# A change to a kernel

A Trainium2 kernel in raw Bass for eight cores. Each change is traced through the code before it is run; then its result is given, and at the end why.

## The inputs

From the reference program:

~~~python
kernel_name = 'mk_conv_preact_d2_conv_nchw256_b1e158'
_drawn_inputs = setup_inputs
def setup_inputs(seed: int = 0):
    np.random.seed(seed)
    _w = jnp.asarray
    def _rec_inputs():
        import jax
        import jax.numpy as jnp
        _gk = jax.random.key(seed)
        x = -0.000125 + 0.9999 * jax.random.normal(jax.random.fold_in(_gk, 1), (8, 256, 128, 128), jnp.float32)
        return x
    x = _rec_inputs()
    def _L0_conv_setup():
        import jax, jax.numpy as jnp
        import numpy as np
        HEADS = 4
        DIM_HEAD = 32
        EPS = 1e-05
        key = jax.random.key(seed)
        ks = jax.random.split(key, 4)
        B, dim, H, W = (8, 256, 128, 128)
        hidden = HEADS * DIM_HEAD
        x = jax.random.normal(ks[0], (B, dim, H, W), dtype=jnp.float32)
        qkv_w = jax.random.normal(ks[1], (3 * hidden, dim), dtype=jnp.float32) * (1.0 / np.sqrt(dim))
        conv_w = jax.random.normal(ks[2], (dim, hidden), dtype=jnp.float32) * (1.0 / np.sqrt(hidden))
        conv_b = jax.random.normal(ks[3], (dim,), dtype=jnp.float32) * 0.01
        gamma = jnp.ones((dim,), dtype=jnp.float32)
        beta = jnp.zeros((dim,), dtype=jnp.float32)
        return {'x': x, 'qkv_w': qkv_w, 'conv_w': conv_w, 'conv_b': conv_b, 'gamma': gamma, 'beta': beta}
    _L0_conv_all = _L0_conv_setup()
    _L0_conv_in = {k: v for k, v in _L0_conv_all.items() if k in ('qkv_w', 'conv_w', 'conv_b', 'gamma', 'beta', )}
    del _L0_conv_all
    def _L1_conv_setup():
        import jax, jax.numpy as jnp
        import numpy as np
        key = jax.random.key(seed)
        k1, k2, k3, k4 = jax.random.split(key, 4)
        B, C, O, H, W = (32, 256, 256, 56, 56)
        HID = max(C // 16, 8)
        x = jax.random.normal(k1, (B, C, H, W), dtype=jnp.float32)
        w_conv = jax.random.normal(k2, (O, C, 1, 1), dtype=jnp.float32) / np.sqrt(C)
        w_se1 = jax.random.normal(k3, (HID, C), dtype=jnp.float32) / np.sqrt(C)
        w_se_out = jax.random.normal(k4, (O * C, HID), dtype=jnp.float32) / np.sqrt(HID)
        return {'x': x, 'w_conv': w_conv, 'w_se1': w_se1, 'w_se_out': w_se_out}
    _L1_conv_all = _L1_conv_setup()
    _L1_conv_in = {k: v for k, v in _L1_conv_all.items() if k in ('w_conv', 'w_se1', 'w_se_out', )}
    del _L1_conv_all
    return {
        "x": x,
        "L0_conv_qkv_w": _L0_conv_in["qkv_w"],
        "L0_conv_conv_w": _L0_conv_in["conv_w"],
        "L0_conv_conv_b": _L0_conv_in["conv_b"],
        "L0_conv_gamma": _L0_conv_in["gamma"],
        "L0_conv_beta": _L0_conv_in["beta"],
        "L1_conv_w_conv": _L1_conv_in["w_conv"],
        "L1_conv_w_se1": _L1_conv_in["w_se1"],
        "L1_conv_w_se_out": _L1_conv_in["w_se_out"],
    }
def setup_inputs(seed=0):
    import zlib
    import numpy as np
    out = dict(_drawn_inputs(seed))
    spreads = {'L0_conv_gamma': (1.0, 0.6), 'L0_conv_beta': (0.0, 0.1)}
    factors = {'L0_conv_qkv_w': 8.0, 'L0_conv_conv_w': 8.0, 'L0_conv_conv_b': 8.0}
    for name, (base, spread) in spreads.items():
        noise = np.random.default_rng([zlib.crc32(name.encode()), seed]).standard_normal(out[name].shape)
        drawn = base * np.exp(spread * noise) if base else spread * noise
        out[name] = jnp.asarray(drawn.astype(out[name].dtype))
    for name, factor in factors.items():
        out[name] = (out[name] * factor).astype(out[name].dtype)
    return out
~~~

## The kernel

This version passes the check below. Parts that the changes do not touch are left out, as marked.

~~~python
import concourse.bass as bass
from concourse import mybir
from contextlib import ExitStack
F32 = mybir.dt.float32
F32R = mybir.dt.float32r
ALU = mybir.AluOpType
ACT = mybir.ActivationFunctionType
AXX = mybir.AxisListType.X
P = 128
HEADS, DH = 4, 32
HID = HEADS * DH
GC = 8
T = 512
NT = T // P
EPS = 1e-5
BIG = 3.0e38
PARTS = ((0, 0), (0, 1), (1, 0))
TERMS_PE = 8
def block_program(nc, x, x_tok, qkv_t, conv_t, vecs_in, w1_t, se1_t, se_w, out):
    NCH = x.shape[0]
    NH = x.shape[2]
    N = NCH * T
    C = NH * P
    J = se1_t.shape[2]
    S1C = C + 2
    TERMS_DVE = J - TERMS_PE
    PAIRS = NCH // 2
    pieces = [(c, 2) for c in range(0, NCH - 8, 2)] + [(c, 1) for c in range(NCH - 8, NCH - 1)]
    q_dram = nc.dram_tensor("q_dram", (NCH, P, T), F32, kind="Internal").ap()
    se_dram = nc.dram_tensor("se_dram", (P, J, C), F32, kind="Internal").ap()
    ctx = ExitStack()
    with ctx:
        def sb(name, shape, dtype=F32):
            return ctx.enter_context(nc.sbuf_tensor(name, shape, dtype))
        def sem(name):
            return ctx.enter_context(nc.semaphore(name))
        x_sb = sb("x_sb", [P, NCH, NH, T])
# ... lines 38 to 43 left out
        WB = wT[:, :, 0:C]
        wqk = sb("wqk", [P, 2, NH, 2 * HID], F32R)
        MThl = wqk[:, :, :, :].rearrange("p s h o -> p (s h o)")[:, 0:2 * C].rearrange("p (s c) -> p s c", s=2)
# ... lines 47 to 50 left out
        work = sb("work", [P, 8 * T])
# ... lines 52 to 56 left out
        e_hl = sb("e_hl", [P, NT, 2, P], F32R)
        WS = e_hl[:, :, :, :].rearrange("p t s c -> p (t s c)").rearrange("p (s h o) -> p s h o", s=2, h=NH)
        xhl = sb("xhl", [P, 2, 2, NH, T], F32R)
        qhl = sb("qhl", [P, 2, 2 * T], F32R)
        qhl_tok = qhl[:, :, :].rearrange("p u (t s c) -> p u t s c", t=NT, s=2)
        x1_first = qhl[:, :, :].rearrange("p u n -> p (u n)").rearrange("p (s h n) -> p s h n", s=2, h=NH)
        xt = sb("xt", [P, 2, NT * C])
        xt_v = xt[:, :, :].rearrange("p u (t c) -> p u t c", t=NT)
        xt_hl = sb("xt_hl", [P, NT, S1C + C], F32R)
        ql = [xt[:, :, :].rearrange("p u c -> p (u c)")[:, n * T:(n + 1) * T] for n in range(4)]
        qm = sb("qm", [P, NT * HEADS])
        qsum = sb("qsum", [P, NT * HEADS])
        negk = sb("negk", [P, 1])
        negmax = sb("negmax", [P, 2])
        alpha = sb("alpha", [P, 2])
        acc = sb("acc", [P, S1C])
# ... lines 73 to 77 left out
        MT = sb("MT", [P, C])
# ... lines 79 to 89 left out
        qs = bn_rest[:, 0:NCH]
        qinv = bn_rest[:, NCH:NCH + 2 * NT * HEADS].rearrange("p (u a) -> p u a", u=2)
        hid = convT[:, 0:4 * J].rearrange("p (s j) -> p s j", s=4)
        se1R = convT[:, 4 * J:(4 + NH) * J].rearrange("p (h j) -> p h j", h=NH)
        sq = convT[:, (4 + NH) * J:(4 + NH) * J + NH * PAIRS].rearrange("p (h c) -> p h c", h=NH)
        xt_flat = xt_hl[:, :, :].rearrange("p t c -> p (t c)")
        q_parts = [WS[:, :, :, :].rearrange("p s h o -> p s (h o)")]
        q_parts += [qhl[:, u, :].rearrange("p (s n) -> p s n", s=2) for u in range(2)]
        q_parts += [xt_flat[:, 0:2 * T].rearrange("p (s n) -> p s n", s=2)]
        NQB = len(q_parts)
        scratch = xt_flat[:, 2 * T:4 * T].rearrange("p (c n) -> p c n", c=2)
        se_sb = [xhl[:, :, :, :, :].rearrange("p u s h n -> p (u s h n)").bitcast(F32).rearrange("p (j o) -> p j o", j=J),
                 work[:, :].rearrange("p (j o) -> p j o", j=J)]
        diag = [xt[:, :, :].rearrange("p u c -> p (u c)")[:, n * P:(n + 1) * P] for n in range(TERMS_PE)]
        PS = ctx.enter_context(nc.psum_tensor("PS", [P, 8, T], F32))
        ps_k = [PS[:, 0, :], PS[:, 7, :]]
        ps_qc, ps_qt, ps_eT, ps_qT = PS[:, 1, :], PS[:, 2, :], PS[:, 3, :], PS[:, 4, :]
        ps_S, ps_gram = PS[:, 5, 0:S1C], PS[:, 6, 0:2 * HID]
        ring = [PS[:, 0, :], PS[:, 7, :], PS[:, 1, :], PS[:, 2, :]]
        ps_sT, ps_ctx = [PS[:, 3, 0:P], PS[:, 2, 0:P]], PS[:, 3, C:C + P]
        ps_mt, ps_gm = PS[:, 5, 0:C], PS[:, 3, 0:C]
        ps_wb = [PS[:, 5, 0:C], PS[:, 6, 0:C]]
        ps_gmean, ps_gvar, ps_const = (PS[:, 4, n:n + NH] for n in (0, 8, 16))
        ps_hid = PS[:, 4, 32:32 + J]
        ps_ymean, ps_yvar = PS[:, 4, 64:64 + NH], PS[:, 4, 72:72 + NH]
# ... lines 115 to 118 left out
        se_bounced, se_in = sem("se_bounced"), [sem(f"se_in{h}") for h in range(NH)]
# ... lines 120 to 127 left out
        eT_ps, eh_ready, el_ready, S_ps, acc_done = (sem(n) for n in ("eT_ps", "eh_ready", "el_ready", "S_ps", "acc_done"))
        xth_ready, xtl_ready = sem("xth_ready"), sem("xtl_ready")
        qc_ps, qc_sb, qt_ps, q_shift = (sem(n) for n in ("qc_ps", "qc_sb", "qt_ps", "q_shift"))
        q_exp, q_inv, qn_ready, qh_ready, ql_ready = (sem(n) for n in ("q_exp", "q_inv", "qn_ready", "qh_ready", "ql_ready"))
        qT_ps, qT_sb, gram_ps = sem("qT_ps"), sem("qT_sb"), sem("gram_ps")
        q_st = [sem(f"q_st{u}") for u in range(2)]
        sT_ps, sT_act, sT_dve, ctx_ps, ctxm_ready, mt_ps = (
            sem(n) for n in ("sT_ps", "sT_act", "sT_dve", "ctx_ps", "ctxm_ready", "mt_ps"))
        mth_ready, mtl_ready, mt_ready = (sem(n) for n in ("mth_ready", "mtl_ready", "mt_ready"))
        gram_ready, mu_ready, gm_ps, ymean_ps, pz_ready, yvar_ps, yvar_ready, ydev_ready = (
            sem(n) for n in ("gram_ready", "mu_ready", "gm_ps", "ymean_ps", "pz_ready", "yvar_ps", "yvar_ready", "ydev_ready"))
        q_in = [sem(f"q_in{n}") for n in range(4)]
        mixh_dve, mixh_act, mixl_ready = sem("mixh_dve"), sem("mixh_act"), sem("mixl_ready")
        ring_full, ring_used, sq_done = sem("ring_full"), sem("ring_used"), sem("sq_done")
        mean1_ready, gmean1_ps, var1_ready, gvar1_ps, gvar1_ready, dev1_ready = (
            sem(n) for n in ("mean1_ready", "gmean1_ps", "var1_ready", "gvar1_ps", "gvar1_ready", "dev1_ready"))
        se1r_ready, hidden_ps, hidden_exp, hid_ready = (sem(n) for n in ("se1r_ready", "hidden_ps", "hidden_exp", "hid_ready"))
        diag_ready, wb_step, wb_ps, wb_ready, wsh_ready, ws_ready, const_ps = (
            sem(n) for n in ("diag_ready", "wb_step", "wb_ps", "wb_ready", "wsh_ready", "ws_ready", "const_ps"))
        x1h_ready, x1l_pool, x1l_dve, x1_used = (sem(n) for n in ("x1h_ready", "x1l_pool", "x1l_dve", "x1_used"))
        stored = sem("stored")
        SE_PIECES = 4
        SE_IN = 16 * SE_PIECES
        MIXED = NH * NCH
        block = ctx.enter_context(nc.Block())
        def mix_high_ready(engine, n):
            engine.wait_ge(q_in[n % 4], 16 * (n // 4 + 1))
            if n >= NQB:
                engine.wait_ge(ring_full, NH * (n - NQB + 1))
            elif n in (1, 2):
                engine.wait_ge(gram_ps, NCH - 2 + n)
            else:
                engine.wait_ge(S_ps, NCH)
        @block.sync
        def _(sp):
            for n, (c, size) in enumerate(pieces):
                sp.dma_start(x_sb[:, c:c + size, :, :].rearrange("p c h n -> p c (h n)"),
                             x[c:c + size].rearrange("c p h n -> p c (h n)")).then_inc(x_in[n], 16)
                if n == 1:
                    sp.dma_start(wT[:, :, :], qkv_t).then_inc(wqk_in, 16)
            for h in range(NH):
                sp.dma_start(x_sb[:, NCH - 1, h, :], x[NCH - 1, :, h, :]).then_inc(x_last[h], 16)
            def load_tokens(g):
                u = g % 2
                if g >= 2:
                    sp.wait_ge(xtl_ready, g - 1)
                sp.dma_start(xt_v[:, u, :, :], x_tok[g]).then_inc(xt_in[u], 16)
            def spill(g):
                sp.wait_ge(qT_sb, g + 1)
                sp.dma_start(q_dram[g], qT[:, g % 2, :]).then_inc(q_st[g % 2], 16)
            def load_queries(n):
                if n >= 4:
                    sp.wait_ge(mixl_ready, n - 3)
                sp.dma_start(ql[n % 4], q_dram[n]).then_inc(q_in[n % 4], 16)
            for g in range(2):
                load_tokens(g)
            sp.dma_start(convT[:, :], conv_t).then_inc(wc_in, 16)
            sp.dma_start(vecs[:, :, :], vecs_in).then_inc(vec_in, 16)
            sp.dma_start(w1T[:, :, :], w1_t).then_inc(w1_in, 16)
            sp.dma_start(se1T[:, :, :], se1_t).then_inc(se1_in, 16)
            sp.dma_start(se_dram, se_w[0]).then_inc(se_bounced, 16)
            for g in range(NCH):
                if g >= 1:
                    spill(g - 1)
                if g + 2 < NCH:
                    load_tokens(g + 2)
            for u in range(2):
                sp.wait_ge(q_st[u], 16 * (NCH // 2 - 1))
            sp.wait_ge(xtl_ready, NCH - 1)
            for n in range(2):
                load_queries(n)
            sp.wait_ge(xtl_ready, NCH)
            for n in range(2, 4):
                load_queries(n)
            spill(NCH - 1)
            for u in range(2):
                sp.wait_ge(q_st[u], 16 * (NCH // 2))
            sp.wait_ge(gram_ps, NCH)
            sp.wait_ge(se_bounced, 16)
            for n in range(4, NCH):
                load_queries(n)
                k, rest = divmod(n - 6, 3)
                if rest == 0 and 0 <= k < NH * SE_PIECES:
                    h, k = divmod(k, SE_PIECES)
                    js = slice(k * (J // SE_PIECES), (k + 1) * (J // SE_PIECES))
                    sp.dma_start(se_sb[h][:, js, :], (se_dram, se_w[1])[h][:, js, :]).then_inc(se_in[h], 16)
            for n in range(NCH):
                if n < NCH - 1:
                    sp.wait_ge(ring_used, MIXED + NH * (n + 1))
                    sp.dma_start(out[n], x_sb[:, n, :, :]).then_inc(stored, 16)
                else:
                    for h in range(NH):
                        sp.wait_ge(ring_used, MIXED + NH * n + h + 1)
                        sp.dma_start(out[n, :, h, :], x_sb[:, n, h, :]).then_inc(stored, 16)
            sp.wait_ge(stored, 16 * (NCH - 1 + NH))
        @block.gpsimd
        def _(pool):
            gp = nc.gpsimd
            steps = [0]
            def step(ins):
                steps[0] += 1
                ins.then_inc(pool_step, 1)
                pool.wait_ge(pool_step, steps[0])
            step(gp.memset(ident[:, :], 0.0))
            step(gp.affine_select(out=ident[:, :], in_=ident[:, :], compare_op=ALU.not_equal, fill=1.0,
# ... lines 233 to 242 left out
            pool.sem_inc(consts, 1)
            pool.wait_ge(xgvar_ready, 1)
            gp.tensor_tensor(RR, S1, powers[:, :], ALU.pow).then_inc(xdev_ready, 1)
            def low_tokens(g):
                pool.wait_ge(xth_ready, g + 1)
                gp.tensor_tensor(xt_hl[:, :, S1C:S1C + C], xt_v[:, g % 2, :, :], xt_hl[:, :, 0:C].bitcast(F32),
                                 ALU.subtract).then_inc(xtl_ready, 1)
            low_tokens(0)
            for g in range(NCH):
                u = g % 2
                pool.wait_ge(q_inv, g + 1)
                q4 = q_sb[:, u, :, :].rearrange("p (t e) d -> p t e d", e=HEADS)
                gp.tensor_tensor(q4, q4, qinv[:, u, :].rearrange("p (t e) -> p t e", e=HEADS)[:, :, :, None]
                                 .to_broadcast([P, NT, HEADS, DH]), ALU.mult).then_inc(qn_ready, 1)
                if g + 1 < NCH:
                    low_tokens(g + 1)
                if g == NCH - 1:
                    break
                pool.wait_ge(qh_ready, g + 1)
                gp.tensor_tensor(qhl_tok[:, u, :, 1, :], q_tok[:, u, :, :], qhl_tok[:, u, :, 0, :].bitcast(F32),
                                 ALU.subtract).then_inc(ql_ready, 1)
            def mix_low(n):
                pool.wait_ge((mixh_dve, mixh_act)[n % 2], n // 2 + 1)
                gp.tensor_tensor(q_parts[n % NQB][:, 1, :], ql[n % 4], q_parts[n % NQB][:, 0, :].bitcast(F32),
                                 ALU.subtract).then_inc(mixl_ready, 1)
            for n in range(2):
                mix_low(n)
            pool.wait_ge(yvar_ready, 1)
            gp.tensor_tensor(RS, VB, powers[:, :], ALU.pow).then_inc(ydev_ready, 1)
            for n in range(2, NCH):
                mix_low(n)
            def low(n, h):
                pool.wait_ge(x1h_ready, NH * n + h + 1)
                dst = x1_first if n == 0 else xhl[:, n % 2, :, :, :]
                gp.tensor_tensor(dst[:, 1, h, :], x_sb[:, n, h, :], dst[:, 0, h, :].bitcast(F32),
                                 ALU.subtract).then_inc(x1l_pool, 1)
            pool.wait_ge(gvar1_ready, 1)
            gp.tensor_tensor(R1, S1, powers[:, :], ALU.pow).then_inc(dev1_ready, 1)
            for h in range(NH):
                low(0, h)
# ... lines 283 to 285 left out
        def _(act):
# ... lines 287 to 291 left out
            def high(g):
                if g >= 2:
                    act.wait_ge(qc_ps, g - 1)
                sc.activation(xhl[:, g % 2, 0, :, :], x_sb[:, g, :, :], ACT.Copy).then_inc(xh_ready, 1)
            act.wait_ge(x_in[0], 16)
            for g in range(2):
                high(g)
            act.wait_ge(xdev_ready, 1)
            for w in (1, 0):
                cols = slice(w * HID, (w + 1) * HID)
                for h in range(NH):
                    sc.activation(wqk[:, 0, h, cols], wT[:, h, cols], ACT.Copy, scale=RR[:, h:h + 1]).then_inc(wh_ready, 1)
            def exp_k(g):
                u = g % 2
                act.wait_ge(negmax_ready, g + 1)
                if g >= 2:
                    act.wait_ge(eT_ps, g - 1)
                sc.activation(e_k[:, u, :], ps_k[u], ACT.Exp, bias=negmax[:, u:u + 1]).then_inc(ek_ready, 1)
                if g >= 2:
                    act.wait_ge(acc_done, g - 1)
                sc.activation(alpha[:, u:u + 1], negmax[:, 1 - u:2 - u], ACT.Exp, scale=-1.0,
                              bias=negmax[:, u:u + 1]).then_inc(alpha_ready, 1)
            def copy_eT(g):
                act.wait_ge(eT_ps, g + 1)
                if g >= 1:
                    act.wait_ge(S_ps, g)
                sc.activation(e_hl[:, :, 0, :], ps_eT.rearrange("p (t c) -> p t c", t=NT), ACT.Copy).then_inc(eh_ready, 1)
            def high_tokens(g):
                act.wait_ge(xt_in[g % 2], 16 * (g // 2 + 1))
                if g >= 1:
                    act.wait_ge(S_ps, g)
                sc.activation(xt_hl[:, :, 0:C], xt_v[:, g % 2, :, :], ACT.Copy).then_inc(xth_ready, 1)
            def copy_qc(g):
                act.wait_ge(qc_ps, g + 1)
                if g >= 2:
                    act.wait_ge(qt_ps, g - 1)
                sc.activation(qc[:, g % 2, :], ps_qc, ACT.Identity, bias=qbias[:, 0:1]).then_inc(qc_sb, 1)
            def exp_q(g):
                act.wait_ge(q_shift, g + 1)
                sc.activation(q_sb[:, g % 2, :, :], q_sb[:, g % 2, :, :], ACT.Exp).then_inc(q_exp, 1)
            def high_q(g):
                act.wait_ge(qn_ready, g + 1)
                if g >= 2:
                    act.wait_ge(gram_ps, g - 1)
                sc.activation(qhl_tok[:, g % 2, :, 0, :], q_tok[:, g % 2, :, :], ACT.Copy).then_inc(qh_ready, 1)
            def copy_qT(g):
                act.wait_ge(qT_ps, g + 1)
                if g >= 2:
                    act.wait_ge(q_st[g % 2], 16 * (g // 2))
                sc.activation(qT[:, g % 2, :], ps_qT, ACT.Copy, accum_out=qs[:, g:g + 1]).then_inc(qT_sb, 1)
            high_tokens(0)
            act.wait_ge(qbias_ps, 1)
            sc.activation(qbias[:, :], ps_qbias, ACT.Copy).then_inc(qbias_ready, 1)
            for g in range(NCH + 1):
                if g >= 1:
# ... lines 347 to 358 left out
                if 1 <= g < NCH:
                    high_tokens(g)
                if g + 2 < NCH:
                    high(g + 2)
            act.wait_ge(vbias_ps, 1)
            sc.activation(vbias[:, :], ps_vbias, ACT.Copy).then_inc(vbias_ready, 1)
            high_q(NCH - 1)
            copy_qT(NCH - 1)
            act.wait_ge(sT_ps, 1)
            sc.activation(sT[:, 0, :], ps_sT[0], ACT.Copy, scale=RR[:, 0:1]).then_inc(sT_act, 1)
            act.wait_ge(mt_ps, 1)
            sc.activation(MT[:, :], ps_mt, ACT.Copy).then_inc(mt_ready, 1)
            sc.activation(MThl[:, 0, :], ps_mt, ACT.Copy).then_inc(mth_ready, 1)
            def squares(n):
                for h in range(NH):
                    act.wait_ge(ring_used, NH * (2 * n + 1) + h + 1)
                    if n + h >= 1:
                        act.wait_ge(sq_done, NH * n + h)
                    sc.activation(scratch, x_sb[:, 2 * n:2 * n + 2, h, :], ACT.Square, bias=NB[:, h:h + 1],
                                  accum_out=sq[:, h, n:n + 1]).then_inc(sq_done, 1)
            def mix_high(n):
                if n < NCH:
                    mix_high_ready(act, n)
                    sc.activation(q_parts[n % NQB][:, 0, :], ql[n % 4], ACT.Copy).then_inc(mixh_act, 1)
            for n in range(1, NQB, 2):
                mix_high(n)
            for n in range(PAIRS):
                mix_high(NQB + 2 * n + 1)
                squares(n)
            act.wait_ge(ring_full, MIXED)
            for h in range(NH):
                sc.activation(x1_first[:, 0, h, :], x_sb[:, 0, h, :], ACT.Copy).then_inc(x1h_ready, 1)
            act.wait_ge(hidden_ps, 1)
            sc.activation(hid[:, 0, :], ps_hid, ACT.Exp, scale=-1.0).then_inc(hidden_exp, 1)
            act.wait_ge(hid_ready, 1)
            for n in range(TERMS_PE):
                j = TERMS_DVE + n
                sc.activation(diag[n], ident[:, :], ACT.Copy, scale=hid[:, 3, j:j + 1]).then_inc(diag_ready, 1)
            for h in range(NH):
                act.wait_ge(wb_ready, h + 1)
                sc.activation(WS[:, 0, h, :], WB[:, h, :], ACT.Copy, scale=R1[:, h:h + 1]).then_inc(wsh_ready, 1)
            for n in range(1, NCH):
                for h in range(NH):
                    if n >= 3:
                        if h == 0:
                            act.wait_ge(x1_used, n - 2)
                        else:
                            act.wait_ge(ring_full, MIXED + NH * (n - 1))
                    sc.activation(xhl[:, n % 2, 0, h, :], x_sb[:, n, h, :], ACT.Copy).then_inc(x1h_ready, 1)
        @block.tensor
        def _(pe):
# ... lines 410 to 412 left out
            def warm(n):
                for _ in range(n):
                    mm(ps_k[0][:, 0:P], ident[:, :], ident[:, :], start=True, stop=True)
            pe.wait_ge(x_in[-3], 16)
            warm(16)
            pe.wait_ge(xstat_ready, 1)
            mm(ps_gmean, group[:, :], mv[:, :, 0], start=True, stop=True).then_inc(xmean_ps, 1)
            pe.wait_ge(xvar_ready, 1)
            mm(ps_gvar, group[:, :], SVAR, start=True, stop=True).then_inc(xgvar_ps, 1)
            def project(dst, g, w):
                n = 0
                for h in range(NH):
                    if g == 0:
                        pe.wait_ge(wl_ready, NH * (1 - w) + h + 1)
                    for a, b in PARTS:
                        last = mm(dst, wqk[:, a, h, w * HID:(w + 1) * HID], xhl[:, g % 2, b, h, :],
                                  start=(n == 0), stop=(n == len(PARTS) * NH - 1))
                        n += 1
                return last
            def product_k(g):
                pe.wait_ge(xl_ready, g + 1)
                if g >= 2:
                    pe.wait_ge(ek_ready, g - 1)
                project(ps_k[g % 2], g, 1).then_inc(k_ps, 1)
            def product_q(g):
                if g >= 1:
                    pe.wait_ge(qc_sb, g)
                project(ps_qc, g, 0).then_inc(qc_ps, 1)
            def tokens_of(dst, src):
                for t in range(NT):
                    last = transpose(dst[:, t * P:(t + 1) * P], src[:, t * P:(t + 1) * P], ident[:, :])
                return last
            def transpose_k(g):
                pe.wait_ge(ek_ready, g + 1)
                if g >= 1:
                    pe.wait_ge(el_ready, g)
                tokens_of(ps_eT, e_k[:, g % 2, :]).then_inc(eT_ps, 1)
            def transpose_q(g):
                pe.wait_ge(qc_sb, g + 1)
                if g >= 1:
                    pe.wait_ge(q_shift, g)
                tokens_of(ps_qt, qc[:, g % 2, :]).then_inc(qt_ps, 1)
            def transpose_back(g):
                pe.wait_ge(qn_ready, g + 1)
                if g >= 1:
                    pe.wait_ge(qT_sb, g)
                for t in range(NT):
                    last = transpose(ps_qT[:, t * P:(t + 1) * P], q_tok[:, g % 2, t, :], ident[:, :])
                last.then_inc(qT_ps, 1)
            def product_S(g):
                pe.wait_ge(el_ready, g + 1)
                pe.wait_ge(xtl_ready, g + 1)
                if g >= 1:
                    pe.wait_ge(acc_done, g)
                for t in range(NT):
                    high, low = xt_hl[:, t, 0:S1C], xt_hl[:, t, S1C:S1C + C]
                    mm(ps_S, e_hl[:, t, 0, :], high, start=(t == 0), stop=False)
                    mm(ps_S[:, 0:C], e_hl[:, t, 0, :], low, start=False, stop=False)
                    last = mm(ps_S, e_hl[:, t, 1, :], high, start=False, stop=(t == NT - 1))
                last.then_inc(S_ps, 1)
            def gram_matrix(g):
                pe.wait_ge(ql_ready, g + 1)
                for t in range(NT):
                    last = mm(ps_gram, qhl_tok[:, g % 2, t, 0, :],
                              qhl_tok[:, g % 2, t, :, :].rearrange("p s c -> p (s c)"),
                              start=(g == 0 and t == 0), stop=(g == NCH - 1 and t == NT - 1))
                last.then_inc(gram_ps, 1)
# ... lines 480 to 525 left out
            pe.wait_ge(ctxm_ready, 1)
            mm(ps_mt, ctxm[:, :], convT[:, :], start=True, stop=True).then_inc(mt_ps, 1)
            def mixed(n):
                pe.wait_ge(mixl_ready, n + 1)
                for h in range(NH):
                    if n >= 2:
                        pe.wait_ge(ring_used, NH * (n - 2) + h + 1)
                    for m, (a, b) in enumerate(PARTS):
                        last = mm(ring[n % 2 * NH + h], MThl[:, a, h * P:(h + 1) * P], q_parts[n % NQB][:, b, :],
                                  start=(m == 0), stop=(m == len(PARTS) - 1))
                    last.then_inc(ring_full, 1)
            pe.wait_ge(qc_sb, NCH)
            pe.wait_ge(q_shift, NCH)
            warm(2)
            pe.wait_ge(mt_ready, 1)
            pe.wait_ge(gram_ready, 1)
            mm(ps_gm, gram_q[:, :], MT[:, :], start=True, stop=True).then_inc(gm_ps, 1)
            pe.wait_ge(mu_ready, 1)
            for h in range(NH):
                ins = mm(ps_ymean[:, h:h + 1], MT[:, h * P:(h + 1) * P], mu[:, 1:2], start=True, stop=True)
            ins.then_inc(ymean_ps, 1)
            pe.wait_ge(pz_ready, 1)
            for h in range(NH):
                ins = mm(ps_yvar[:, h:h + 1], pz[:, h * P:(h + 1) * P], ones[:, 0:1], start=True, stop=True)
            ins.then_inc(yvar_ps, 1)
            pe.wait_ge(mtl_ready, 1)
            for n in range(NCH):
                mixed(n)
            pe.wait_ge(ring_used, MIXED - 2)
            warm(8)
            pe.wait_ge(mean1_ready, 1)
            mm(ps_gmean, group[:, :], MEAN1, start=True, stop=True).then_inc(gmean1_ps, 1)
            warm(3)
            pe.wait_ge(var1_ready, 1)
            mm(ps_gvar, group[:, :], SVAR, start=True, stop=True).then_inc(gvar1_ps, 1)
            pe.wait_ge(w1_in, 16)
            warm(6)
# ... lines 563 to 569 left out
            for h in range(NH):
                pe.wait_ge(se_in[h], SE_IN)
                for n in range(TERMS_PE):
                    if h == 0:
# ... lines 574 to 576 left out
            for n in range(NCH):
                parts = x1_first if n == 0 else xhl[:, n % 2, :, :, :]
                for o in range(NH):
                    pe.wait_ge(ring_used, MIXED + NH * (n - 2) + o + 1)
                order = [(h, o) for h in range(NH) for o in range(NH)]
                if n == NCH - 1:
# ... lines 583 to 605 left out
        def _(dve):
            v_ = nc.vector
            def low(g):
                dve.wait_ge(xh_ready, g + 1)
                v_.tensor_tensor(xhl[:, g % 2, 1, :, :], x_sb[:, g, :, :], xhl[:, g % 2, 0, :, :].bitcast(F32),
                                 ALU.subtract).then_inc(xl_ready, 1)
# ... lines 612 to 648 left out
            def maximum_k(g):
                u = g % 2
                dve.wait_ge(k_ps, g + 1)
                v_.tensor_reduce(negk[:, :], ps_k[u], axis=AXX, op=ALU.max, negate=True)
                dve.drain()
                if g >= 1:
                    dve.wait_ge(alpha_ready, g)
                v_.tensor_tensor(negmax[:, u:u + 1], negmax[:, 1 - u:2 - u], negk[:, :], ALU.min)\
                  .then_inc(negmax_ready, 1)
            def shift_q(g):
                u = g % 2
                dve.wait_ge(qt_ps, g + 1)
                q4 = ps_qt.rearrange("p (t e d) -> p t e d", t=NT, d=DH)
                qm4 = qm[:, :].rearrange("p (t e) -> p t e", e=HEADS)
                v_.tensor_reduce(qm4, q4, axis=AXX, op=ALU.max)
                dve.drain()
                if g >= 2:
                    dve.wait_ge(qT_ps, g - 1)
                    dve.wait_ge(ql_ready, g - 1)
                v_.tensor_tensor(q_sb[:, u, :, :].rearrange("p (t e) d -> p t e d", e=HEADS), q4,
                                 qm4[:, :, :, None].to_broadcast([P, NT, HEADS, DH]), ALU.subtract).then_inc(q_shift, 1)
            def sums_q(g):
                u = g % 2
                dve.wait_ge(q_exp, g + 1)
                v_.tensor_reduce(qsum[:, :], q_sb[:, u, :, :], axis=AXX, op=ALU.add)
                dve.drain()
                if g >= 2:
                    dve.wait_ge(qn_ready, g - 1)
                v_.reciprocal(qinv[:, u, :], qsum[:, :]).then_inc(q_inv, 1)
            def accumulate(g):
                u = g % 2
                dve.wait_ge(S_ps, g + 1)
                dve.wait_ge(alpha_ready, g + 1)
                v_.scalar_tensor_tensor(acc[:, :], acc[:, :], alpha[:, u:u + 1], ps_S, ALU.mult, ALU.add)\
                  .then_inc(acc_done, 1)
            def low_e(g):
                dve.wait_ge(eh_ready, g + 1)
                v_.tensor_tensor(e_hl[:, :, 1, :], ps_eT.rearrange("p (t c) -> p t c", t=NT),
                                 e_hl[:, :, 0, :].bitcast(F32), ALU.subtract).then_inc(el_ready, 1)
            for g in range(NCH + 1):
                if g >= 1:
# ... lines 690 to 704 left out
            dve.drain()
            u = (NCH - 1) % 2
            dve.wait_ge(qh_ready, NCH)
            v_.tensor_tensor(qhl_tok[:, u, :, 1, :], q_tok[:, u, :, :], qhl_tok[:, u, :, 0, :].bitcast(F32),
                             ALU.subtract).then_inc(ql_ready, 1)
            def mix_high(n):
                if n % 2 == 0 and n < NCH:
                    mix_high_ready(dve, n)
                    v_.tensor_copy(q_parts[n % NQB][:, 0, :], ql[n % 4]).then_inc(mixh_dve, 1)
            v_.reciprocal(sinv[:, :], acc[:, C:C + 1])
            dve.wait_ge(sT_ps, 1)
            v_.tensor_scalar(sT[:, 1, :], ps_sT[1], RR[:, 1:2], None, ALU.mult).then_inc(sT_dve, 1)
            mix_high(0)
            dve.wait_ge(vbias_ready, 1)
            dve.wait_ge(ctx_ps, 1)
            v_.scalar_tensor_tensor(ctxm[:, :], ps_ctx, sinv[:, 0:1], vbias[:, :], ALU.mult, ALU.add)
            dve.drain()
            v_.tensor_tensor(ctxm[:, :], ctxm[:, :], headmask[:, :], ALU.mult).then_inc(ctxm_ready, 1)
            dve.wait_ge(gram_ps, NCH)
            v_.tensor_copy(gram[:, :], ps_gram)
            dve.drain()
# ... lines 726 to 729 left out
            dve.drain()
            v_.tensor_scalar(mu[:, 1:2], mu[:, 0:1], 1.0 / N, None, ALU.mult).then_inc(mu_ready, 1)
            dve.wait_ge(mth_ready, 1)
            v_.tensor_tensor(MThl[:, 1, :], MT[:, :], MThl[:, 0, :].bitcast(F32), ALU.subtract).then_inc(mtl_ready, 1)
            dve.wait_ge(vec_in, 16)
            dve.wait_ge(gm_ps, 1)
# ... lines 736 to 743 left out
            dve.drain()
            dve.wait_ge(yvar_ps, 1)
            for h in range(NH):
                ins = v_.tensor_scalar(VB[:, h:h + 1], ps_yvar[:, h:h + 1], VAR1[:, h:h + 1], EPS, ALU.subtract, ALU.max)
            ins.then_inc(yvar_ready, 1)
            v_.tensor_tensor(TT, vecs[:, 0, :], TT, ALU.subtract)
            mix_high(2)
            dve.wait_ge(ydev_ready, 1)
            v_.tensor_tensor(A, RS, vecs[:, 1, :], ALU.mult)
            dve.drain()
            def add_mixed(n):
                for h in range(NH):
                    dve.wait_ge(ring_full, NH * n + h + 1)
                    v_.scalar_tensor_tensor(x_sb[:, n, h, :], ring[n % 2 * NH + h], A[:, h:h + 1], x_sb[:, n, h, :],
                                            ALU.mult, ALU.add).then_inc(ring_used, 1)
            for n in range(NCH):
                add_mixed(n)
                mix_high(n + NQB)
            v_.tensor_tensor(AD, A, DELTA, ALU.mult)
            v_.tensor_tensor(CC, TT, A, ALU.mult)
            dve.drain()
            v_.tensor_tensor(MEAN1, mv[:, :, 0], AD, ALU.add)
            v_.tensor_tensor(CC, CC, vecs[:, 2, :], ALU.add)
            dve.drain()
            v_.tensor_tensor(MEAN1, MEAN1, CC, ALU.add).then_inc(mean1_ready, 1)
            v_.tensor_tensor(D2, AD, AD, ALU.mult)
            dve.wait_ge(gmean1_ps, 1)
            v_.tensor_tensor(DEV1, MEAN1, ps_gmean, ALU.subtract)
            v_.tensor_tensor(VEC, CC, ps_gmean, ALU.subtract)
            dve.drain()
            v_.tensor_tensor(DEV, DEV1, DEV1, ALU.mult)
            dve.drain()
            v_.tensor_tensor(D2, DEV, D2, ALU.subtract)
            dve.wait_ge(sq_done, NH * PAIRS)
            v_.tensor_reduce(SQS, sq[:, :, :], axis=AXX, op=ALU.add)
            dve.drain()
            v_.scalar_tensor_tensor(SVAR, SQS, 1.0 / N, D2, ALU.mult, ALU.add).then_inc(var1_ready, 1)
            for h in range(NH):
                v_.tensor_scalar(spread[:, h, :], ones[:, :], DEV1[:, h:h + 1], None, ALU.mult)
            dve.wait_ge(gvar1_ps, 1)
            v_.tensor_scalar(S1, ps_gvar, EPS, None, ALU.add).then_inc(gvar1_ready, 1)
            dve.wait_ge(se1_in, 16)
            dve.wait_ge(dev1_ready, 1)
# ... lines 787 to 793 left out
            dve.drain()
            v_.tensor_tensor(hid[:, 3, :], ps_hid, hid[:, 2, :], ALU.mult).then_inc(hid_ready, 1)
            dve.drain()
            for h in range(NH):
                dve.wait_ge(se_in[h], SE_IN)
            for j in range(TERMS_DVE):
                for h in range(NH):
# ... lines 801 to 808 left out
            for h in range(NH):
                dve.wait_ge(wb_ps, h + 1)
                v_.tensor_tensor(WB[:, h, :], WB[:, h, :], ps_wb[h], ALU.add).then_inc(wb_ready, 1)
                dve.wait_ge(wsh_ready, h + 1)
                v_.scalar_tensor_tensor(WS[:, 1, h, :], WB[:, h, :], R1[:, h:h + 1],
                                        WS[:, 0, h, :].bitcast(F32), ALU.mult, ALU.subtract).then_inc(ws_ready, 1)
            for n in range(NCH):
                if n + 1 < NCH:
# ... lines 817 to 827 left out
def kernel(x, L0_conv_qkv_w, L0_conv_conv_w, L0_conv_conv_b, L0_conv_gamma, L0_conv_beta,
# ... lines 829 to 833 left out
    B, C, H, W = x.shape
    N, NH = H * W, C // P
    NCH = N // T
# ... lines 837 to 839 left out
    J = np.asarray(L1_conv_w_se1).shape[0]
# ... lines 841 to 855 left out
    ins = [nc.dram_tensor(name, a.shape, mybir.dt.from_np(a.dtype), kind="ExternalInput").ap()
           for name, a in maps[0].items()]
    out = nc.dram_tensor("x2", maps[0]["x"].shape, F32, kind="ExternalOutput").ap()
# ... lines 859 to 863 left out
~~~

## The check

Each version is built for the chip and then run in the instruction-level simulator with its race detector on. The run must end, and the outputs must be finite and agree with the reference within bounds. A version can fail by a data race, a semaphore race, a deadlock, NaN or inf, wrong values, a read of memory that it has not written, or a refusal by the build. The simulator fills memory that was never written with NaN and refuses most reads of bytes that still belong to an earlier tile. The race detector takes semaphore waits and drains, with what follows from them, as order. Queue order serves between TensorE's matmuls and transposes, except in the row-tile case below; on another engine it does not order a compute instruction's write after an earlier compute instruction's read, whatever the distance. It also counts as data races, when nothing orders them, two engines on one PSUM bank and 32-partition quadrant, reads included; two matmuls from different row tiles of one tiling mode into one bank and quadrant; and two Pool instructions in which different Q7 cores both read or both write the same 16 partitions, the cores being counted from each operand's start partition. A wait on an engine's compute instruction covers its earlier compute instructions. Most reads of SBUF or PSUM bytes last written under another tensor's name are refused, padding included.

## Change 1, to the kernel above

~~~diff
--- before.py
+++ after.py
@@ -3,6 +3,7 @@
 from contextlib import ExitStack
 F32 = mybir.dt.float32
 F32R = mybir.dt.float32r
+BF16 = mybir.dt.bfloat16
 ALU = mybir.AluOpType
 ACT = mybir.ActivationFunctionType
 AXX = mybir.AxisListType.X
@@ -63,7 +64,6 @@
         xt = sb("xt", [P, 2, NT * C])
         xt_v = xt[:, :, :].rearrange("p u (t c) -> p u t c", t=NT)
         xt_hl = sb("xt_hl", [P, NT, S1C + C], F32R)
-        ql = [xt[:, :, :].rearrange("p u c -> p (u c)")[:, n * T:(n + 1) * T] for n in range(4)]
         qm = sb("qm", [P, NT * HEADS])
         qsum = sb("qsum", [P, NT * HEADS])
         negk = sb("negk", [P, 1])
@@ -93,11 +93,19 @@
         se1R = convT[:, 4 * J:(4 + NH) * J].rearrange("p (h j) -> p h j", h=NH)
         sq = convT[:, (4 + NH) * J:(4 + NH) * J + NH * PAIRS].rearrange("p (h c) -> p h c", h=NH)
         xt_flat = xt_hl[:, :, :].rearrange("p t c -> p (t c)")
-        q_parts = [WS[:, :, :, :].rearrange("p s h o -> p s (h o)")]
-        q_parts += [qhl[:, u, :].rearrange("p (s n) -> p s n", s=2) for u in range(2)]
-        q_parts += [xt_flat[:, 0:2 * T].rearrange("p (s n) -> p s n", s=2)]
-        NQB = len(q_parts)
-        scratch = xt_flat[:, 2 * T:4 * T].rearrange("p (c n) -> p c n", c=2)
+        pair_slots = [xhl[:, 0, :, :, :],
+                      xt_flat[:, 0:4 * T].rearrange("p (c s n) -> p c s n", c=2, s=2),
+                      qhl[:, :, :].rearrange("p c (s n) -> p c s n", s=2)]
+        q_pairs = [pair_slots[n % 3] if n < 12 else pair_slots[1 + n % 2] for n in range(PAIRS)]
+        q_before = [n - 3 if n < 12 else (10, 11, 12, 13)[n - 12] for n in range(PAIRS)]
+        raw_slots = [xt[:, u, :].rearrange("p (c n) -> p c n", c=2) for u in range(2)]
+        raw_slots += [work[:, 2 * w * T:2 * (w + 1) * T].rearrange("p (c n) -> p c n", c=2) for w in (3, 0, 1)]
+        raw_slot = [n % 5 if n < 10 else (n - 10) % 3 for n in range(PAIRS)]
+        raw_use = [raw_slot[:n + 1].count(raw_slot[n]) for n in range(PAIRS)]
+        q_raw = [raw_slots[raw_slot[n]] for n in range(PAIRS)]
+        raw_before = [n - 5 if n < 13 else n - 3 for n in range(PAIRS)]
+        scratch = work[:, 4 * T:6 * T].bitcast(BF16).rearrange("p (c n) -> p c n", c=4)
+        scratch_last = e_hl[:, :, :, :].rearrange("p t s c -> p (t s c)").rearrange("p (c n) -> p c n", c=2)
         se_sb = [xhl[:, :, :, :, :].rearrange("p u s h n -> p (u s h n)").bitcast(F32).rearrange("p (j o) -> p j o", j=J),
                  work[:, :].rearrange("p (j o) -> p j o", j=J)]
         diag = [xt[:, :, :].rearrange("p u c -> p (u c)")[:, n * P:(n + 1) * P] for n in range(TERMS_PE)]
@@ -105,6 +113,7 @@
         ps_k = [PS[:, 0, :], PS[:, 7, :]]
         ps_qc, ps_qt, ps_eT, ps_qT = PS[:, 1, :], PS[:, 2, :], PS[:, 3, :], PS[:, 4, :]
         ps_S, ps_gram = PS[:, 5, 0:S1C], PS[:, 6, 0:2 * HID]
+        mix_ring = [PS[:, 2 * n:2 * n + 2, :] for n in range(4)]
         ring = [PS[:, 0, :], PS[:, 7, :], PS[:, 1, :], PS[:, 2, :]]
         ps_sT, ps_ctx = [PS[:, 3, 0:P], PS[:, 2, 0:P]], PS[:, 3, C:C + P]
         ps_mt, ps_gm = PS[:, 5, 0:C], PS[:, 3, 0:C]
@@ -136,8 +145,8 @@
         mth_ready, mtl_ready, mt_ready = (sem(n) for n in ("mth_ready", "mtl_ready", "mt_ready"))
         gram_ready, mu_ready, gm_ps, ymean_ps, pz_ready, yvar_ps, yvar_ready, ydev_ready = (
             sem(n) for n in ("gram_ready", "mu_ready", "gm_ps", "ymean_ps", "pz_ready", "yvar_ps", "yvar_ready", "ydev_ready"))
-        q_in = [sem(f"q_in{n}") for n in range(4)]
-        mixh_dve, mixh_act, mixl_ready = sem("mixh_dve"), sem("mixh_act"), sem("mixl_ready")
+        q_in = [sem(f"q_in{n}") for n in range(5)]
+        mixh_dve, mixh_act, mixh_pool, mixl_ready = (sem(n) for n in ("mixh_dve", "mixh_act", "mixh_pool", "mixl_ready"))
         ring_full, ring_used, sq_done = sem("ring_full"), sem("ring_used"), sem("sq_done")
         mean1_ready, gmean1_ps, var1_ready, gvar1_ps, gvar1_ready, dev1_ready = (
             sem(n) for n in ("mean1_ready", "gmean1_ps", "var1_ready", "gvar1_ps", "gvar1_ready", "dev1_ready"))
@@ -148,16 +157,19 @@
         stored = sem("stored")
         SE_PIECES = 4
         SE_IN = 16 * SE_PIECES
-        MIXED = NH * NCH
+        MIXED = NH * PAIRS
+        SQUARES = PAIRS // 2 + 1
         block = ctx.enter_context(nc.Block())
         def mix_high_ready(engine, n):
-            engine.wait_ge(q_in[n % 4], 16 * (n // 4 + 1))
-            if n >= NQB:
-                engine.wait_ge(ring_full, NH * (n - NQB + 1))
-            elif n in (1, 2):
-                engine.wait_ge(gram_ps, NCH - 2 + n)
+            engine.wait_ge(q_in[raw_slot[n]], 16 * raw_use[n])
+            if n >= 3:
+                engine.wait_ge(ring_full, NH * (q_before[n] + 1))
+            elif n == 0:
+                engine.wait_ge(qc_ps, NCH - 1)
+            elif n == 1:
+                engine.wait_ge(S_ps, NCH)
             else:
-                engine.wait_ge(S_ps, NCH)
+                engine.wait_ge(gram_ps, NCH)
         @block.sync
         def _(sp):
             for n, (c, size) in enumerate(pieces):
@@ -176,9 +188,13 @@
                 sp.wait_ge(qT_sb, g + 1)
                 sp.dma_start(q_dram[g], qT[:, g % 2, :]).then_inc(q_st[g % 2], 16)
             def load_queries(n):
-                if n >= 4:
-                    sp.wait_ge(mixl_ready, n - 3)
-                sp.dma_start(ql[n % 4], q_dram[n]).then_inc(q_in[n % 4], 16)
+                if n >= 5:
+                    sp.wait_ge(mixl_ready, raw_before[n] + 1)
+                sp.dma_start(q_raw[n], q_dram[2 * n:2 * n + 2].rearrange("c p n -> p c n"))\
+                  .then_inc(q_in[raw_slot[n]], 16)
+            def load_se(h, k):
+                js = slice(k * (J // SE_PIECES), (k + 1) * (J // SE_PIECES))
+                sp.dma_start(se_sb[h][:, js, :], (se_dram, se_w[1])[h][:, js, :]).then_inc(se_in[h], 16)
             for g in range(2):
                 load_tokens(g)
             sp.dma_start(convT[:, :], conv_t).then_inc(wc_in, 16)
@@ -194,23 +210,35 @@
             for u in range(2):
                 sp.wait_ge(q_st[u], 16 * (NCH // 2 - 1))
             sp.wait_ge(xtl_ready, NCH - 1)
-            for n in range(2):
-                load_queries(n)
+            load_queries(0)
+            sp.wait_ge(qt_ps, NCH)
+            load_queries(2)
+            sp.wait_ge(eT_ps, NCH)
+            load_queries(3)
             sp.wait_ge(xtl_ready, NCH)
-            for n in range(2, 4):
-                load_queries(n)
+            load_queries(1)
             spill(NCH - 1)
+            sp.wait_ge(ql_ready, NCH)
+            load_queries(4)
             for u in range(2):
                 sp.wait_ge(q_st[u], 16 * (NCH // 2))
-            sp.wait_ge(gram_ps, NCH)
             sp.wait_ge(se_bounced, 16)
-            for n in range(4, NCH):
+            sp.wait_ge(qc_ps, NCH)
+            for n in range(5, PAIRS):
                 load_queries(n)
-                k, rest = divmod(n - 6, 3)
-                if rest == 0 and 0 <= k < NH * SE_PIECES:
-                    h, k = divmod(k, SE_PIECES)
-                    js = slice(k * (J // SE_PIECES), (k + 1) * (J // SE_PIECES))
-                    sp.dma_start(se_sb[h][:, js, :], (se_dram, se_w[1])[h][:, js, :]).then_inc(se_in[h], 16)
+                if n in (8, 9):
+                    load_se(0, n - 6)
+                if n == 13:
+                    load_se(1, 0)
+                    load_se(1, 1)
+                    sp.wait_ge(ring_full, NH * 10)
+                    load_se(0, 0)
+                if n == 14:
+                    load_se(0, 1)
+            sp.wait_ge(sq_done, NH * (SQUARES - 2))
+            load_se(1, 2)
+            sp.wait_ge(mixl_ready, PAIRS)
+            load_se(1, 3)
             for n in range(NCH):
                 if n < NCH - 1:
                     sp.wait_ge(ring_used, MIXED + NH * (n + 1))
@@ -261,15 +289,25 @@
                 pool.wait_ge(qh_ready, g + 1)
                 gp.tensor_tensor(qhl_tok[:, u, :, 1, :], q_tok[:, u, :, :], qhl_tok[:, u, :, 0, :].bitcast(F32),
                                  ALU.subtract).then_inc(ql_ready, 1)
+            def mix_high(n):
+                mix_high_ready(pool, n)
+                gp.tensor_copy(q_pairs[n][:, :, 0, :], q_raw[n]).then_inc(mixh_pool, 1)
             def mix_low(n):
-                pool.wait_ge((mixh_dve, mixh_act)[n % 2], n // 2 + 1)
-                gp.tensor_tensor(q_parts[n % NQB][:, 1, :], ql[n % 4], q_parts[n % NQB][:, 0, :].bitcast(F32),
+                if n == 1:
+                    pool.wait_ge(mixh_dve, 1)
+                elif n % 2 == 0:
+                    pool.wait_ge(mixh_act, n // 2 + 1)
+                else:
+                    pool.wait_ge(mixh_pool, n // 2)
+                gp.tensor_tensor(q_pairs[n][:, :, 1, :], q_raw[n], q_pairs[n][:, :, 0, :].bitcast(F32),
                                  ALU.subtract).then_inc(mixl_ready, 1)
-            for n in range(2):
+            for n in range(3):
                 mix_low(n)
             pool.wait_ge(yvar_ready, 1)
             gp.tensor_tensor(RS, VB, powers[:, :], ALU.pow).then_inc(ydev_ready, 1)
-            for n in range(2, NCH):
+            for n in range(3, PAIRS):
+                if n % 2 == 1:
+                    mix_high(n)
                 mix_low(n)
             def low(n, h):
                 pool.wait_ge(x1h_ready, NH * n + h + 1)
@@ -362,29 +400,31 @@
                     high(g + 2)
             act.wait_ge(vbias_ps, 1)
             sc.activation(vbias[:, :], ps_vbias, ACT.Copy).then_inc(vbias_ready, 1)
+            def mix_high(n):
+                mix_high_ready(act, n)
+                sc.activation(q_pairs[n][:, :, 0, :], q_raw[n], ACT.Copy).then_inc(mixh_act, 1)
+            mix_high(0)
             high_q(NCH - 1)
             copy_qT(NCH - 1)
             act.wait_ge(sT_ps, 1)
             sc.activation(sT[:, 0, :], ps_sT[0], ACT.Copy, scale=RR[:, 0:1]).then_inc(sT_act, 1)
+            mix_high(2)
             act.wait_ge(mt_ps, 1)
             sc.activation(MT[:, :], ps_mt, ACT.Copy).then_inc(mt_ready, 1)
             sc.activation(MThl[:, 0, :], ps_mt, ACT.Copy).then_inc(mth_ready, 1)
-            def squares(n):
-                for h in range(NH):
-                    act.wait_ge(ring_used, NH * (2 * n + 1) + h + 1)
-                    if n + h >= 1:
-                        act.wait_ge(sq_done, NH * n + h)
-                    sc.activation(scratch, x_sb[:, 2 * n:2 * n + 2, h, :], ACT.Square, bias=NB[:, h:h + 1],
-                                  accum_out=sq[:, h, n:n + 1]).then_inc(sq_done, 1)
-            def mix_high(n):
-                if n < NCH:
-                    mix_high_ready(act, n)
-                    sc.activation(q_parts[n % NQB][:, 0, :], ql[n % 4], ACT.Copy).then_inc(mixh_act, 1)
-            for n in range(1, NQB, 2):
-                mix_high(n)
-            for n in range(PAIRS):
-                mix_high(NQB + 2 * n + 1)
-                squares(n)
+            def squares(n, h):
+                pairs = (2 * n, 2) if n < SQUARES - 2 else (SQUARES - 2 + n, 1)
+                act.wait_ge(ring_used, NH * (sum(pairs) - 1) + h + 1)
+                if n + h >= 1:
+                    act.wait_ge(sq_done, NH * n + h)
+                sc.activation(scratch if pairs[1] == 2 else scratch_last, x_sb[:, 2 * pairs[0]:2 * sum(pairs), h, :], ACT.Square,
+                              bias=NB[:, h:h + 1], accum_out=sq[:, h, n:n + 1]).then_inc(sq_done, 1)
+            mix_high(4)
+            for n in range(SQUARES):
+                squares(n, 0)
+                if 2 * n + 6 < PAIRS:
+                    mix_high(2 * n + 6)
+                squares(n, 1)
             act.wait_ge(ring_full, MIXED)
             for h in range(NH):
                 sc.activation(x1_first[:, 0, h, :], x_sb[:, 0, h, :], ACT.Copy).then_inc(x1h_ready, 1)
@@ -530,9 +570,10 @@
                 for h in range(NH):
                     if n >= 2:
                         pe.wait_ge(ring_used, NH * (n - 2) + h + 1)
-                    for m, (a, b) in enumerate(PARTS):
-                        last = mm(ring[n % 2 * NH + h], MThl[:, a, h * P:(h + 1) * P], q_parts[n % NQB][:, b, :],
-                                  start=(m == 0), stop=(m == len(PARTS) - 1))
+                    for c in range(2):
+                        for m, (a, b) in enumerate(PARTS):
+                            last = mm(mix_ring[n % 2 * NH + h][:, c, :], MThl[:, a, h * P:(h + 1) * P],
+                                      q_pairs[n][:, c, b, :], start=(m == 0), stop=(m == len(PARTS) - 1))
                     last.then_inc(ring_full, 1)
             pe.wait_ge(qc_sb, NCH)
             pe.wait_ge(q_shift, NCH)
@@ -549,7 +590,9 @@
                 ins = mm(ps_yvar[:, h:h + 1], pz[:, h * P:(h + 1) * P], ones[:, 0:1], start=True, stop=True)
             ins.then_inc(yvar_ps, 1)
             pe.wait_ge(mtl_ready, 1)
-            for n in range(NCH):
+            for n in range(PAIRS):
+                if n == 1:
+                    pe.wait_ge(yvar_ready, 1)
                 mixed(n)
             pe.wait_ge(ring_used, MIXED - 2)
             warm(8)
@@ -708,13 +751,12 @@
             v_.tensor_tensor(qhl_tok[:, u, :, 1, :], q_tok[:, u, :, :], qhl_tok[:, u, :, 0, :].bitcast(F32),
                              ALU.subtract).then_inc(ql_ready, 1)
             def mix_high(n):
-                if n % 2 == 0 and n < NCH:
-                    mix_high_ready(dve, n)
-                    v_.tensor_copy(q_parts[n % NQB][:, 0, :], ql[n % 4]).then_inc(mixh_dve, 1)
+                mix_high_ready(dve, n)
+                v_.tensor_copy(q_pairs[n][:, :, 0, :], q_raw[n]).then_inc(mixh_dve, 1)
             v_.reciprocal(sinv[:, :], acc[:, C:C + 1])
             dve.wait_ge(sT_ps, 1)
             v_.tensor_scalar(sT[:, 1, :], ps_sT[1], RR[:, 1:2], None, ALU.mult).then_inc(sT_dve, 1)
-            mix_high(0)
+            mix_high(1)
             dve.wait_ge(vbias_ready, 1)
             dve.wait_ge(ctx_ps, 1)
             v_.scalar_tensor_tensor(ctxm[:, :], ps_ctx, sinv[:, 0:1], vbias[:, :], ALU.mult, ALU.add)
@@ -747,18 +789,16 @@
                 ins = v_.tensor_scalar(VB[:, h:h + 1], ps_yvar[:, h:h + 1], VAR1[:, h:h + 1], EPS, ALU.subtract, ALU.max)
             ins.then_inc(yvar_ready, 1)
             v_.tensor_tensor(TT, vecs[:, 0, :], TT, ALU.subtract)
-            mix_high(2)
             dve.wait_ge(ydev_ready, 1)
             v_.tensor_tensor(A, RS, vecs[:, 1, :], ALU.mult)
             dve.drain()
             def add_mixed(n):
                 for h in range(NH):
                     dve.wait_ge(ring_full, NH * n + h + 1)
-                    v_.scalar_tensor_tensor(x_sb[:, n, h, :], ring[n % 2 * NH + h], A[:, h:h + 1], x_sb[:, n, h, :],
-                                            ALU.mult, ALU.add).then_inc(ring_used, 1)
-            for n in range(NCH):
+                    v_.scalar_tensor_tensor(x_sb[:, 2 * n:2 * n + 2, h, :], mix_ring[n % 2 * NH + h], A[:, h:h + 1],
+                                            x_sb[:, 2 * n:2 * n + 2, h, :], ALU.mult, ALU.add).then_inc(ring_used, 1)
+            for n in range(PAIRS):
                 add_mixed(n)
-                mix_high(n + NQB)
             v_.tensor_tensor(AD, A, DELTA, ALU.mult)
             v_.tensor_tensor(CC, TT, A, ALU.mult)
             dve.drain()
@@ -774,8 +814,8 @@
             v_.tensor_tensor(DEV, DEV1, DEV1, ALU.mult)
             dve.drain()
             v_.tensor_tensor(D2, DEV, D2, ALU.subtract)
-            dve.wait_ge(sq_done, NH * PAIRS)
-            v_.tensor_reduce(SQS, sq[:, :, :], axis=AXX, op=ALU.add)
+            dve.wait_ge(sq_done, NH * SQUARES)
+            v_.tensor_reduce(SQS, sq[:, :, 0:SQUARES], axis=AXX, op=ALU.add)
             dve.drain()
             v_.scalar_tensor_tensor(SVAR, SQS, 1.0 / N, D2, ALU.mult, ALU.add).then_inc(var1_ready, 1)
             for h in range(NH):
~~~

### Trace

1. The hunks, in order.
 - Names: `BF16` is added. `ql` is replaced by `q_raw` over five slots: `xt` halves and `work` quarters 3, 0, 1.
 - `q_parts` is replaced by `q_pairs` over `xhl[:,0]`, `xt_flat`, `qhl`. `scratch` moves to `work[:, 4T:6T]` as bf16; `scratch_last` lies on `e_hl`.
 - PSUM: `mix_ring`, four two-bank pieces. Semaphores: five `q_in`, new `mixh_pool`, `MIXED = NH*PAIRS`, `SQUARES = PAIRS//2+1`.
 - `mix_high_ready`: new waits. SP: loads of pairs, and the `load_se` pieces re-timed.
 - Pool: odd high copies from 3 on. ACT: even high copies; squares over four chunks. PE: `mixed` over pairs, with a `yvar_ready` wait at n=1. DVE: high copy of pair 1 only, adds over pairs, reduce over `SQUARES`.

2. Constants. N=16384 and T=512 give NCH=32; NH=2, C=256, PAIRS=16, J=16, S1C=258, MIXED=32, SQUARES=9. `xt_flat` has 4*514=2056 columns and 4T=2048 are used. An `xt` half is 1024=2T. The bf16 scratch is 2048 elements, [4,512], matching `x_sb[:, 4n:4n+4, h, :]`. `scratch_last` is 1024 elements, [2,512]. No buffer grows.

3. Slot tables. Pair slots for n=0..11 are n%3; 12..15 use 1,2,1,2. `q_before` gives 10, 11, 12, 13 there, and 10%3=1, 11%3=2, so each names the true previous user. Slot 0 is last used by n=9. Raw slots for 10..15 are 0,1,2,0,1,2. `raw_before` for 10, 11, 12 is 5, 6, 7, and for 13..15 it is 10, 11, 12; all are the true predecessors. Work slots 3 and 4 end at n=8 and 9.

4. High and low counts. ACT increments `mixh_act` for 0,2,4,6,...,14, so `n // 2 + 1` matches. Pool counts 3 as 1, and `n // 2` =1 matches. Pool waits on its own `mixh_pool` before `mix_low`. Reuse of a pair slot waits on `ring_full` of the last `h` of the previous user, and that matmul followed `mixl_ready`.

5. PSUM. `mixed(0)` takes banks 0-3, `mixed(1)` banks 4-7. Could DVE still read `ps_yvar` in bank 4? `pe.wait_ge(yvar_ready, 1)` precedes `mixed(1)`. Bank 5 `ps_mt` is read by ACT before `mth_ready`, hence before `mtl_ready`. Bank 6 is copied before `gram_ready`. Bank 3 `ps_gm` is read in lines left out, and `pz_ready` plausibly follows it. The tail `warm(8)` writes bank 0 after `ring_used` 30, which leaves only banks 4-7 outstanding. DVE reads two banks in one operand, one PSUM input only, which is legal.

6. Deadlock question: ACT now stands at `mix_high(0)` before `high_q(31)`. It needs `qc_ps` 31 and load 0, which needs spills to 29 and `xtl_ready` 31; none depends on `high_q(31)`. `mix_high(2)` needs `gram_ps` 32, which follows DVE's `ql_ready` after `high_q(31)`; the sT copy precedes it. `mix_high(4)` needs `ring_full` 4, so `mixed(1)`, which needs pairs 0 and 1. `mix_high(6)` needs `ring_full` 8: `mixed(3)` uses Pool's pair 3. SP's `ring_full` 20 needs only loads up to 9. No cycle shows.

7. SE loads. `load_se(0,2)` and `(0,3)` fill `xhl[:,1]` after `qc_ps` 32. `(0,0)` waits for `ring_full` 20, the end of `mixed(9)`. `(1,0)` and `(1,1)` come after `mixl_ready` 11, past pairs 8 and 9. `(1,2)` covers scratch and waits for `sq_done` 14, squares 0..6. `(1,3)` waits for `mixl_ready` 16. These close.

8. Early users of `work`. Load 2 (6T:8T) waits `qt_ps` 32, which fits a last read of `qc`. Load 3 (0:2T) waits `eT_ps` 32, which fits `e_k`. Load 4 (2T:4T) waits `ql_ready` 32, which fits `q_sb`/`q_tok`. The lines that define these views are left out. Yet `e_k`, `qc`, `q_sb` and `qT` are each two buffers of T columns, together exactly 8T. That leaves 4T:6T, the new scratch, for `qT`.

9. Is the first scratch write ordered after the last reads of `qT`? The readers are the DMAs `sp.dma_start(q_dram[g], qT[:, g % 2, :]).then_inc(q_st[g % 2], 16)`, for g=30 and g=31. Their completion is `q_st[u]` at 16*16=256. SP first waits for only 240, which covers g=28 and 29. The wait for 256 comes after `load_queries(4)` and before `load_queries(5)`.

10. What does `squares(0, 0)` know? It waits for `ring_used` NH*(2-1)+0+1=3, the add of pair 1, half 0. That follows `mixed(1)`, which needs `mixl_ready` 2 (loads 0 and 1) and `yvar_ready`. ACT has also passed `mix_high(4)`: `q_in[4]` 16 and `ring_full` 4. Load 4 is issued after spill 31 but SP had not waited for its completion. The DMA page of the Trainium skill states that issue on one queue does not order DMAs' completion; only the semaphore does.

11. Could another path carry the 256? Loads 5 and later do, but the first to consume one is Pool's `mix_high(5)`, then ACT's `mix_high(6)`, which stands after `squares(0, 0)`. ACT's own `copy_qT(31)` waits `q_st[1]` 240 only. The DVE chain (gram, mu, pz, yvar, A) has no printed wait on `q_st`. Before the change scratch lay in `xt_flat`, and every refill of `work` came from SP after the 256 waits. So no older printed wait covers this write. The activation writes all of 4T:6T, both `qT` buffers.

12. Remaining places. `scratch_last` on `e_hl` is written for n=7, 8, then `WS` after `hid_ready`, which follows DVE's `sq_done` 18. `sq[:, :, 0:9]` is all written. Squares 7 and 8 take pairs 14 and 15. `diag` on `xt` and `x1_first` on `qhl` follow `ring_full` 32. These close.

13. Weighing. Slots, counts, banks and SE reloads close. The open place is the bf16 scratch over what must be `qT`: `squares(0, 0)` writes while the reads by spills 30 and 31 are not covered by any wait reaching ACT. The placement is inferred from sizes and waits, since its lines are left out. In time the spills would normally be long finished, but the detector takes semaphore waits and drains, with what follows from them, as order, not time. The forecast is a data race on that region.

Verdict before the run: it fails with a data race (chance of passing: 27 in 100).

### Result

The version passed the check.

## Why change 1 passed

A near version failed with a data race:

~~~text
RaceCondition: Single-core race (core 0)
WRITE(work) without proper synchronization with prior op READ(work) which is Activation instruction #307, but this WRITE is only synchronized with Activation instructions through #304. The current op is SDMA packets on HWDGE queue of SP (qSPDynamicHW) engines 0,1,2,3,4,5,6,7,8,9,10,11,12,13,14,15 (#106 on engine 0).
Prior Instruction I-1459 : ACT Activation wait:S[ring_full]>=12 out=[dt.float32r@qhl_set:[[2048, 128], [1024, 2], [1, 512]]] in=[dt.float32@work_set:[[4096, 128], [1, 1024]], 0, 1, 0] func=ActivationFunctionType.Copy  update:S[mixh_act]++1
[cut]
~~~

From that version to this one:

~~~diff
--- before.py
+++ after.py
@@ -229,7 +229,6 @@
                 if n in (8, 9):
                     load_se(0, n - 6)
-                if n == 12:
+                if n == 13:
                     load_se(1, 0)
-                if n == 13:
                     load_se(1, 1)
                     sp.wait_ge(ring_full, NH * 10)
~~~

The place that broke in the near version was the early refill of `work` with `se_sb[1]`. Piece 0 covers `work[:, 0:2T]`, which is raw slot 3, and pair 8 reads it last. `load_se(1, 0)` now stands under `if n == 13:`, after `load_queries(13)`. There `raw_before[13]` is 10, so SP has waited for `mixl_ready` 11. Pool's `mix_low(8)` is within that count and itself waited for `mixh_act` 5, ACT's `mix_high(8)`. Both readers of pair 8 are therefore covered. Piece 1, raw slot 4, last read for pair 9, is covered by the same wait.

In the near version the load stood at `n == 12`. `raw_before[12]` is 7, so the wait was `mixl_ready` 8, pairs 0 to 7 only. The message fits exactly: I-1459 waits `ring_full` 12, which is `mix_high(8)` with `q_before` 5. It writes `qhl` (pair slot 2) and reads 1024 columns of `work`. The SP write was ordered with ACT only through #304, not #307. The rule is in the check: semaphore waits, and what follows from them, give the order.

On a chip. No chip run of this version is shown, and a pass in the simulator leaves that open.

The trace in hindsight. Step 10 names the right waits and repeats the page rightly that issue order does not order completion, but it stops there and takes load 4's completion to say nothing about spill 31. Step 11's "no older printed wait covers this write" and step 13's "not covered by any wait reaching ACT" are the false conclusions drawn from that. The page's example of a completion that says nothing is a later DMA on fewer engines. For one queue of one engine the page also says that when a later descriptor completes, an earlier one has finished reading.

Spill 31 and load 4 both have 128 as slowest dimension on each side, so both use all 16 engines of SP's queue, and load 4 is issued later. ACT's `mix_high(4)` waits `q_in[4]` 16 before `squares(0, 0)`. If `qT` is the region under `scratch`, as step 8 infers, that wait covers the reads by spills 30 and 31. The full 256 on `q_st` matters for the data landing in `q_dram`, not for reusing `qT`. That the detector counts it this way is likely, as the pass shows no named pair.

Step 6 also says load 0 needs spills to 29: SP must issue spill 30 first, too. Step 7 closed the near version's place correctly.

To carry over. When a buffer read by a DMA is reused, check whether the new writer has waited for a later DMA on the same queue that runs on all of the same engines, since its completion covers the earlier reads. When a refill moves by one loop trip, recompute the count of the wait just before it against the last reader of those bytes.
